# A change to a kernel

A Trainium2 kernel in raw Bass. Each change is traced through the code before it is run; then its result is given, and at the end why.

## The inputs

From the reference program:

~~~python
kernel_name = 'mk_rec_standalone_d1_rec_r8_511c1a'
~~~

The reference program's inputs, by name, type and shape:

~~~text
r_x_dense: float32 [512, 13]
r_x_sparse: int32 [512, 26]
L0_rec_emb_tables: float32 [26, 6250, 64]
L0_rec_w1: float32 [2002, 2002]
L0_rec_b1: float32 [2002]
L0_rec_w2: float32 [2002, 1]
L0_rec_b2: float32 [1]
~~~

## The kernel

This version passes the check below. Lines that stand in the diff are not repeated here, as marked.

~~~python
from contextlib import ExitStack
import concourse.bass as bass
from concourse import mybir
ALU = mybir.AluOpType
ACT = mybir.ActivationFunctionType
AX = mybir.AxisListType
F32 = mybir.dt.float32
F32R = mybir.dt.float32r
I32 = mybir.dt.int32
U32 = mybir.dt.uint32
P = 128
BATCH, DENSE, FIELDS, VOCAB, K = 512, 13, 26, 6250, 64
PAIRS = FIELDS * (FIELDS - 1) // 2
HID = DENSE + FIELDS * K + PAIRS
BT = BATCH // P
ZT = FIELDS // 2
ROWS_G = FIELDS * FIELDS
HALF = FIELDS // 2
BLOCK_A = [9, 9, 7]
INNER = [n * HALF for n in BLOCK_A]
IT = len(BLOCK_A)
DENSE_AT = 96
NT = ZT + IT
KROWS = [P] * ZT + INNER[:-1] + [DENSE_AT + DENSE + 1]
CHUNKS = [[(0, 502), (502, 500)], [(1002, 500), (1502, 500)]]
HALF_AT = [0, 1002]
HALF_W = [1002, 1000]
HW = max(HALF_W)
RAW = 5
HL = 5
GROUPS = P // 4
PER_BANK = 4
# ... lines 33 to 97 stand in the diff
            return ctx.enter_context(nc.sbuf_tensor(name, shape, dt))
        def sem(name):
            return ctx.enter_context(nc.semaphore(name))
        x_idx = sb("x_idx", [P, BT, FIELDS], I32)
        field_base = sb("field_base", [P, BT, FIELDS], I32)
        wrap = sb("wrap", [P, BT, FIELDS], F32)
        wrapped = sb("wrapped", [P, BT, FIELDS], F32)
        clamped = sb("clamped", [P, BT, FIELDS], F32)
        row_idx = sb("row_idx", [P, BT, FIELDS], U32)
        w_row_idx = sb("w_row_idx", [P, IT], U32)
        dense = sb("dense", [P, BT, DENSE + 1], F32)
        ones = sb("ones", [P, P], F32)
        ident = sb("ident", [P, P], F32)
# ... lines 111 to 117 stand in the diff
        w_in = sb("w_in", [P, IT, HID], F32)
        w_hi = sb("w_hi", [P, HL, HW], F32R)
        w_lo = sb("w_lo", [P, HL, HW], F32R)
        w2_all = sb("w2_all", [P, HID], F32)
        b2_all = sb("b2_all", [P, 1], F32)
        parts = sb("parts", [P, BT, 4], F32)
        logit = sb("logit", [P, BT], F32)
        result = sb("result", [P, BT], F32)
        bank = [ctx.enter_context(nc.psum_tensor(f"bank{n}", [P, 512], F32)) for n in range(8)]
        idx_landed = sem("idx_landed")
# ... lines 128 to 134 stand in the diff
        ones_ready = sem("ones_ready")
        ident_ready = sem("ident_ready")
        et_pad_ready = sem("et_pad_ready")
        x_in_zero = sem("x_in_zero")
        w_in_zero = sem("w_in_zero")
        dense_ones = sem("dense_ones")
        w_in_landed = sem("w_in_landed")
        e_landed = [sem(f"e_landed{t}") for t in range(ZT)]
        w_landed = [sem(f"w_landed{n}") for n in range(RAW)]
        dense_transposed = sem("dense_transposed")
        dense_copied = sem("dense_copied")
        e_transposed = sem("e_transposed")
        et0_ready = sem("et0_ready")
        et1_ready = sem("et1_ready")
        x_hi_ready = sem("x_hi_ready")
        x_split = sem("x_split")
        w_hi_ready = sem("w_hi_ready")
        w_split = sem("w_split")
# ... lines 153 to 189 stand in the diff
            return ET[64 * r:64 * r + 64, :, :, 2 * t + f].rearrange("k g s -> k s g")
        def gram_view(src, s):
            v = src[32 * s:32 * s + FIELDS, 0:PER_BANK * 4 * FIELDS]
            return v.rearrange("i (g s j) -> i g s j", g=PER_BANK, s=4)[:, :, s, :]
# ... lines 194 to 254 stand in the diff
            sp.wait_ge(out_stored, 16)
        @block.gpsimd
        def _(pool):
            nc.gpsimd.iota(field_base[:], [[0, BT], [VOCAB, FIELDS]], base=0, channel_multiplier=0)\
              .then_inc(base_ready, 1)
            nc.gpsimd.memset(ones[:], 1.0).then_inc(ones_ready, 1)
            pool.wait_ge(ones_ready, 1)
            nc.gpsimd.affine_select(out=ident[:], in_=ones[:], compare_op=ALU.is_equal, fill=0.0, base=0,
                                    pattern=[[-1, P]], channel_multiplier=1).then_inc(ident_ready, 1)
            pool.wait_ge(idx_ready, 1)
            for pair in range(2):
                for t in range(ZT):
                    if pair == 1:
                        pool.wait_ge(e_transposed, transposed_count(0, t))
                    for r in range(2):
                        for f in range(2):
                            at = row_idx[:, 2 * pair + r, 2 * t + f:2 * t + f + 1]
# ... lines 272 to 340 stand in the diff
            dve.wait_ge(idx_step, 1)
            nc.vector.tensor_tensor(wrapped[:], x_idx[:], wrap[:], ALU.add).then_inc(idx_step, 1)
            dve.wait_ge(idx_step, 2)
            nc.vector.tensor_scalar(clamped[:], wrapped[:], 0.0, float(VOCAB - 1), ALU.max, ALU.min)\
              .then_inc(idx_step, 1)
# ... lines 346 to 405 stand in the diff
            pe.wait_ge(ident_ready, 1)
            pe.wait_ge(dense_landed, 16)
            pe.wait_ge(dense_ones, 1)
# ... lines 409 to 462 stand in the diff
                    for m, (x, w) in enumerate(((xh, hi), (xh, lo), (xl, hi))):
                        for q, (at, width) in enumerate(CHUNKS[h]):
                            cols = slice(at - HALF_AT[h], at - HALF_AT[h] + width)
# ... lines 466 to 472 stand in the diff
    from concourse.bass_utils import run_bass_kernel_spmd
    triu = {}
    for i in range(FIELDS):
        for j in range(i + 1, FIELDS):
            triu[i, j] = DENSE + FIELDS * K + len(triu)
    w_rows = np.zeros((P, IT), np.uint32)
    a0 = 0
    for m, n in enumerate(BLOCK_A):
        for a in range(n):
            for d in range(HALF):
                i, j = divmod((FIELDS + 1) * (a0 + a) + d + 1, FIELDS)
                w_rows[a * HALF + d, m] = triu[min(i, j), max(i, j)]
        a0 += n
    arrays = {
        "x_dense": np.ascontiguousarray(r_x_dense), "x_sparse": np.ascontiguousarray(r_x_sparse),
        "emb": np.ascontiguousarray(L0_rec_emb_tables), "w1": np.ascontiguousarray(L0_rec_w1),
        "b1": np.ascontiguousarray(L0_rec_b1), "w2": np.ascontiguousarray(L0_rec_w2),
        "b2": np.ascontiguousarray(L0_rec_b2), "w_rows": w_rows,
    }
    nc = bacc.Bacc("TRN2", target_bir_lowering=False, num_devices=1)
# ... lines 493 to 498 stand in the diff
~~~

## The check

Each version is built for the chip and then run in the instruction-level simulator with its race detector on. The run must end, and the outputs must be finite and agree with the reference within bounds. A version can fail by a data race, a semaphore race, a deadlock, NaN or inf, wrong values, a read of memory that it has not written, or a refusal by the build. The simulator fills memory that was never written with NaN and refuses most reads of bytes that still belong to an earlier tile. The race detector takes semaphore waits and drains, with what follows from them, as order. Queue order serves between TensorE's matmuls and transposes, except in the row-tile case below; on another engine it does not order a compute instruction's write after an earlier compute instruction's read, whatever the distance. It also counts as data races, when nothing orders them, two engines on one PSUM bank and 32-partition quadrant, reads included; two matmuls from different row tiles of one tiling mode into one bank and quadrant; and two Pool instructions in which different Q7 cores both read or both write the same 16 partitions, the cores being counted from each operand's start partition. A wait on an engine's compute instruction covers its earlier compute instructions. Most reads of SBUF or PSUM bytes last written under another tensor's name are refused, padding included.

## Change 1, to the kernel above

~~~diff
--- before.py
+++ after.py
@@ -33,65 +33,88 @@
 ROUNDS = GROUPS // PER_BANK
 AUX = 6
 LEAD = 3
+WARM = 16
 FETCH = 7
-PIECES = ([(0, t, h) for t in range(NT) for h in (0, 1)] + [(1, t, 1) for t in range(NT)]
-          + [(2, t, 0) for t in range(NT)])
-CELLS = {(0, 0): [(0, 0), (1, 4)], (0, 1): [(0, 2)],
-         (1, 1): [(1, 0), (2, 4), (3, 2)],
-         (2, 0): [(2, 0), (3, 4)]}
+PIECES = ([(0, t, h) for t in range(ZT) for h in (0, 1)]
+          + [(0, t, h) for h in (1, 0) for t in range(ZT, NT)]
+          + [(1, t, 1) for t in range(NT)] + [(2, t, 0) for t in range(NT)])
+PIECE = {key: n for n, key in enumerate(PIECES)}
+CELLS = {(0, 0): {0: 0, 1: 4}, (0, 1): {0: 2},
+         (1, 1): {1: 0, 2: 4, 3: 2},
+         (2, 0): {2: 0, 3: 4}}
+RINGED = [n for n, (ph, t, h) in enumerate(PIECES) if t < ZT]
+def products(ph, t):
+    return [("product", PIECE[ph, t, h], bt) for h in ((0, 1) if ph == 0 else (2 - ph,)) for bt in CELLS[ph, h]]
+def inner_products(ph, h, bt):
+    return [("product", PIECE[ph, t, h], bt) for t in range(ZT, NT)]
+def mixed(a, b):
+    out = []
+    for n in range(max(len(a), len(b))):
+        out += a[n:n + 1] + b[n:n + 1]
+    return out
 def make_steps():
-    steps = []
-    piece = {key: n for n, key in enumerate(PIECES)}
-    def products(ph, t):
-        out = []
-        for h in ((0, 1) if ph == 0 else (2 - ph,)):
-            out += [("product", piece[ph, t, h], c) for c in range(len(CELLS[ph, h]))]
-        return out
-    def with_gram(parts, pair, rounds):
-        out = []
-        for n, part in enumerate(parts):
-            out.append(part)
-            if n < len(rounds):
-                out.append(("gram", pair, rounds[n]))
-        return out
-    steps += [("transpose", 0, 0), ("transpose", 0, 1)]
-    for t in range(ZT - 2):
-        steps += products(0, t) + [("transpose", 0, t + 2)]
-    steps += with_gram(products(0, ZT - 2) + products(0, ZT - 1), 0, range(6))
-    steps += [("gram", 0, 6), ("gram", 0, 7), ("bounce", 0), ("transpose", 1, 0)]
-    steps += [("inner", 0, m) for m in range(IT)]
-    for m in range(IT):
-        steps += products(0, ZT + m) + [("transpose", 1, 1 + m)]
-    for t in range(9):
-        steps += products(1, t) + [("transpose", 1, t + 4)]
-    steps += with_gram([s for t in (9, 10, 11) for s in products(1, t)], 1, range(ROUNDS))
-    steps += [("bounce", 1)] + products(1, 12) + [("inner", 1, m) for m in range(IT)]
-    for m in range(IT):
-        steps += products(1, ZT + m)
-    for t in range(NT):
-        steps += products(2, t)
+    def gram(bt):
+        return [("gram", bt, rnd) for rnd in range(ROUNDS)]
+    todo = [("transpose", 0, 0)]
+    for t in range(ZT - 1):
+        p = products(0, t)
+        todo += p[:-1] + [("transpose", 0, t + 1)] + p[-1:]
+    p = products(0, ZT - 1)
+    todo += p[:1] + gram(0) + [("bounce", 0)] + p[1:] + gram(1)
+    todo += [("bounce", 1), ("constants",), ("inner", 0)]
+    todo += mixed(inner_products(0, 1, 0) + inner_products(0, 0, 0), [("transpose", 1, t) for t in range(4)])
+    todo += [("inner", 1)] + mixed(inner_products(0, 0, 1), [("transpose", 1, t) for t in (4, 5)])
+    for t in range(7):
+        p = products(1, t)
+        todo += p[:-1] + [("transpose", 1, t + 6)] + p[-1:]
+    p = [s for t in range(7, ZT) for s in products(1, t)]
+    todo += mixed(p[:8], gram(2)) + [("bounce", 2)] + mixed(p[8:16], gram(3)) + [("bounce", 3), ("inner", 2)] + p[16:]
+    todo += inner_products(1, 1, 1) + inner_products(1, 1, 2) + [("inner", 3)] + inner_products(1, 1, 3)
+    todo += [s for t in range(NT) for s in products(2, t)]
+    steps, begun, split, loaded = [], 0, 0, 0
+    left = [len(CELLS[ph, h]) for ph, t, h in PIECES]
+    bounced = False
+    for step in todo:
+        if step[0] == "product":
+            begun = max(begun, step[1])
+        while True:
+            if (split < min(begun + LEAD, len(PIECES) - 1) + 1 and (split < HL or left[split - HL] == 0)
+                    and (bounced or split not in INNER_FIRST)
+                    and (split not in RINGED or RINGED.index(split) < loaded)):
+                steps.append(("split", split))
+                split += 1
+            elif (loaded < len(RINGED) and RINGED[loaded] <= begun + FETCH
+                  and (loaded < RAW or RINGED[loaded - RAW] < split)):
+                steps.append(("load", loaded))
+                loaded += 1
+            else:
+                break
+        steps.append(step)
+        if step[0] == "product":
+            left[step[1]] -= 1
+        bounced = bounced or step[0] == "bounce"
     return steps
+INNER_FIRST = [n for n, (ph, t, h) in enumerate(PIECES) if ph == 0 and t >= ZT]
 STEPS = make_steps()
-SPLITS = [(s[1], s[2] + (ZT if s[0] == "inner" else 0)) for s in STEPS if s[0] in ("transpose", "inner")]
 PRODUCTS = [s[1:] for s in STEPS if s[0] == "product"]
-LAST_CELL = {n: len(CELLS[ph, h]) for n, (ph, t, h) in enumerate(PIECES)}
-def split_count(pair, t):
-    return SPLITS.index((pair, t)) + 1
+TRANSPOSES = [s[1:] for s in STEPS if s[0] == "transpose"]
+SPLITS = [s for s in STEPS if s[0] in ("transpose", "inner")]
+GRAMS = [s[1:] for s in STEPS if s[0] == "gram"]
+AUX_USES = [[s for s in STEPS if s[0] in ("transpose", "gram") and s[2] % 2 == b] for b in range(2)]
+COMPLETE = {}
+for _k, (_n, _bt) in enumerate(PRODUCTS):
+    if PIECES[_n][1] == NT - 1:
+        COMPLETE[_k] = (PIECES[_n][0], CELLS[PIECES[_n][0], PIECES[_n][2]][_bt])
+DRAINS = list(COMPLETE.values())
+def split_count(bt, t):
+    return SPLITS.index(("transpose", bt // 2, t) if t < ZT else ("inner", bt)) + 1
 def transposed_count(pair, t):
-    return [s for s in STEPS if s[0] == "transpose"].index(("transpose", pair, t)) + 1
-def products_through(n, cell=None):
-    return PRODUCTS.index((n, LAST_CELL[n] - 1 if cell is None else cell)) + 1
-def aux_before(step):
-    uses = {0: [("dense",)], 1: []}
-    for s in STEPS:
-        if s == step:
-            break
-        if s[0] == "transpose":
-            uses[s[2] % 2].append(s)
-        if s[0] == "gram":
-            uses[0].append(s)
-            uses[1].append(s)
-    return uses
+    return TRANSPOSES.index((pair, t)) + 1
+def gram_count(bt, rnd, b=None):
+    through = GRAMS[:GRAMS.index((bt, rnd)) + 1]
+    return len([g for g in through if b is None or g[1] % 2 == b])
+def products_through(n):
+    return max(k for k, p in enumerate(PRODUCTS) if p[0] == n) + 1
 def build(nc, x_dense, x_sparse, emb, w1, b1, w2, b2, w_rows, out, gram_dram):
     with ExitStack() as ctx:
         def sb(name, shape, dt):
@@ -111,7 +134,7 @@
         E = sb("E", [P, ZT, 2, 2, K], F32)
         ET = sb("ET", [P, GROUPS, 4, 32], F32)
         G = sb("G", [P, FIELDS, P], F32)
-        x_in = sb("x_in", [P, 2, IT, 2 * P], F32)
+        x_in = sb("x_in", [P, BT, IT, P], F32)
         x_hi = sb("x_hi", [P, NT, BATCH], F32R)
         x_lo = sb("x_lo", [P, NT, BATCH], F32R)
         w_raw = sb("w_raw", [P, RAW, HW], F32)
@@ -128,7 +151,7 @@
         base_ready = sem("base_ready")
         idx_step = sem("idx_step")
         idx_ready = sem("idx_ready")
-        small_landed = sem("small_landed")
+        w_row_idx_landed = sem("w_row_idx_landed")
         bias_landed = sem("bias_landed")
         consts_landed = sem("consts_landed")
         dense_landed = sem("dense_landed")
@@ -153,37 +176,28 @@
         products_done = sem("products_done")
         drained = sem("drained")
         gram_done = sem("gram_done")
-        g0_copied = sem("g0_copied")
-        g1_copied = sem("g1_copied")
+        g_copied = [sem(f"g_copied{b}") for b in range(2)]
         g_stored = sem("g_stored")
-        x_in_landed = sem("x_in_landed")
+        x_in_landed = [sem(f"x_in_landed{bt}") for bt in range(BT)]
         logit_ready = sem("logit_ready")
         result_ready = sem("result_ready")
         out_stored = sem("out_stored")
         emb_rows = emb.rearrange("f v k -> (f v) k")
-        gram_store = [gram_dram[pair].rearrange("(i j) b -> i j b", i=FIELDS) for pair in range(2)]
         z_rows = w1[DENSE:DENSE + FIELDS * K, :].rearrange("(t p) n -> t p n", p=P)
-        ring = {}
-        for n, (ph, t, h) in enumerate(PIECES):
-            if t < ZT:
-                ring[n] = len(ring)
         def w_source(n):
             ph, t, h = PIECES[n]
             if t < ZT:
-                return w_raw[0:P, ring[n] % RAW, 0:HALF_W[h]]
+                return w_raw[0:P, RINGED.index(n) % RAW, 0:HALF_W[h]]
             return w_in[0:KROWS[t], t - ZT, HALF_AT[h]:HALF_AT[h] + HALF_W[h]]
         def w_parts(n):
             ph, t, h = PIECES[n]
             return (w_hi[0:KROWS[t], n % HL, 0:HALF_W[h]], w_lo[0:KROWS[t], n % HL, 0:HALF_W[h]])
         def x_parts(pair, t):
             b = slice(2 * pair * P, (2 * pair + 2) * P)
-            return x_hi[0:KROWS[t], t, b], x_lo[0:KROWS[t], t, b]
-        def wait_w(eng, n):
-            if PIECES[n][1] < ZT:
-                eng.wait_ge(w_landed[ring[n] % RAW], 16 * (ring[n] // RAW + 1))
-            else:
-                eng.wait_ge(w_in_landed, 16 * IT)
-                eng.wait_ge(bias_landed, 32)
+            return x_hi[:, t, b], x_lo[:, t, b]
+        def x_inner_parts(bt):
+            b = slice(bt * P, (bt + 1) * P)
+            return x_hi[:, ZT:NT, b], x_lo[:, ZT:NT, b]
         def et_view(src, r, f):
             return src[64 * f:64 * f + 64, r * P:(r + 1) * P].rearrange("k (s g) -> k s g", s=4)
         def et_place(r, t, f):
@@ -194,61 +208,46 @@
         def gram_place(r, s, rnd):
             v = G[32 * r:32 * r + FIELDS, :, 32 * s + PER_BANK * rnd:32 * s + PER_BANK * (rnd + 1)]
             return v.rearrange("i j g -> i g j")
-        first_use = {}
-        last_use = {}
-        for k, (n, c) in enumerate(PRODUCTS):
-            ph, t, h = PIECES[n]
-            bt, b0 = CELLS[ph, h][c]
-            if t == 0:
-                first_use[k] = (ph, b0)
-            if t == NT - 1:
-                last_use[k] = (ph, b0)
-        drain_order = [last_use[k] for k in sorted(last_use)]
         block = ctx.enter_context(nc.Block())
         @block.sync
         def _(sp):
             sp.dma_start(x_idx[:], x_sparse.rearrange("(p t) f -> p t f", t=BT)).then_inc(idx_landed, 16)
-            def load(n):
-                if n not in ring:
-                    return
-                ph, t, h = PIECES[n]
-                if ring[n] >= RAW:
-                    before = next(m for m in ring if ring[m] == ring[n] - RAW)
-                    sp.wait_ge(w_split, before + 1)
-                sp.dma_start(w_source(n), z_rows[t, :, HALF_AT[h]:HALF_AT[h] + HALF_W[h]])\
-                  .then_inc(w_landed[ring[n] % RAW], 16)
-            for n in range(FETCH):
-                load(n)
-                if n == 1:
-                    sp.wait_ge(w_in_zero, 1)
-                    last = NT - 1 - ZT
-                    sp.dma_start(w_in[DENSE_AT:DENSE_AT + DENSE, last, :], w1[0:DENSE, :])\
-                      .then_inc(bias_landed, 16)
-                    sp.dma_start(w_in[DENSE_AT + DENSE:DENSE_AT + DENSE + 1, last, :],
-                                 b1.rearrange("(a n) -> a n", a=1)).then_inc(bias_landed, 16)
             for step in STEPS:
-                if step[0] == "product" and step[2] == 0 and step[1] + FETCH < len(PIECES):
-                    load(step[1] + FETCH)
+                if step[0] == "load":
+                    m = step[1]
+                    ph, t, h = PIECES[RINGED[m]]
+                    if m == 2:
+                        sp.wait_ge(e_landed[0], 64)
+                    if m >= RAW:
+                        sp.wait_ge(w_split, RINGED[m - RAW] + 1)
+                    sp.dma_start(w_source(RINGED[m]), z_rows[t, :, HALF_AT[h]:HALF_AT[h] + HALF_W[h]])\
+                      .then_inc(w_landed[m % RAW], 16)
+                    if m == RAW - 1:
+                        sp.wait_ge(w_in_zero, 1)
+                        sp.dma_start(w_in[DENSE_AT:DENSE_AT + DENSE, IT - 1, :], w1[0:DENSE, :])\
+                          .then_inc(bias_landed, 16)
+                        sp.dma_start(w_in[DENSE_AT + DENSE:DENSE_AT + DENSE + 1, IT - 1, :],
+                                     b1.rearrange("(a n) -> a n", a=1)).then_inc(bias_landed, 16)
+                if step[0] == "constants":
+                    sp.dma_start(w2_all[:], w2.rearrange("n o -> (o n)").partition_broadcast(P))\
+                      .then_inc(consts_landed, 16)
+                    sp.dma_start(b2_all[:], b2.partition_broadcast(P)).then_inc(consts_landed, 16)
                 if step[0] == "bounce":
-                    pair = step[1]
-                    sp.wait_ge(g0_copied, ROUNDS * (pair + 1))
-                    sp.wait_ge(g1_copied, ROUNDS * (pair + 1))
-                    for r in range(2):
-                        sp.dma_start(gram_store[pair][:, :, r * P:(r + 1) * P], G[32 * r:32 * r + FIELDS])\
-                          .then_inc(g_stored, 16)
-                    sp.wait_ge(g_stored, 32 * (pair + 1))
-                    sp.wait_ge(x_in_zero, 1)
+                    bt = step[1]
+                    r = bt % 2
+                    for b in range(2):
+                        sp.wait_ge(g_copied[b], gram_count(bt, ROUNDS - 1, b))
+                    sp.dma_start(gram_dram[bt].rearrange("(i j) b -> i j b", i=FIELDS), G[32 * r:32 * r + FIELDS])\
+                      .then_inc(g_stored, 16)
+                    sp.wait_ge(g_stored, 16 * (bt + 1))
+                    if bt == 0:
+                        sp.wait_ge(x_in_zero, 2)
                     a0 = 0
-                    for m in range(IT):
-                        n = BLOCK_A[m]
-                        lo = (FIELDS + 1) * a0 + 1
-                        rows = gram_dram[pair, lo:lo + n * (FIELDS + 1), :] if m < IT - 1 else None
-                        if rows is None:
-                            lead = gram_dram[pair, lo - 1:lo - 1 + n * (FIELDS + 1), :]
-                            src = lead.rearrange("(a d) b -> a d b", a=n)[:, 1:1 + HALF, :]
-                        else:
-                            src = rows.rearrange("(a d) b -> a d b", a=n)[:, 0:HALF, :]
-                        sp.dma_start(x_in[0:INNER[m], pair, m, :], src).then_inc(x_in_landed, 16)
+                    for m, n in enumerate(BLOCK_A):
+                        flat = gram_dram[bt, (FIELDS + 1) * a0:(FIELDS + 1) * (a0 + n), :]
+                        sp.dma_start(x_in[0:INNER[m], bt, m, :],
+                                     flat.rearrange("(a d) b -> a d b", a=n)[:, 1:1 + HALF, :])\
+                          .then_inc(x_in_landed[bt], 16)
                         a0 += n
             sp.wait_ge(result_ready, 1)
             sp.dma_start(out.rearrange("(p t) o -> p (t o)", t=BT), result[:]).then_inc(out_stored, 16)
@@ -272,69 +271,65 @@
                             nc.gpsimd.indirect_dma_start(
                                 out=E[:, t, r, f, :], out_offset=None, in_=emb_rows,
                                 in_offset=bass.IndirectOffsetOnAxis(ap=at, axis=0)).then_inc(e_landed[t], 16)
-                    if pair == 0 and t == ZT // 2:
-                        pool.wait_ge(small_landed, 16)
-                        pool.wait_ge(w_in_zero, 1)
-                        for m in range(IT):
-                            nc.gpsimd.indirect_dma_start(
-                                out=w_in[0:INNER[m], m, :], out_offset=None, in_=w1,
-                                in_offset=bass.IndirectOffsetOnAxis(ap=w_row_idx[0:INNER[m], m:m + 1], axis=0))\
-                              .then_inc(w_in_landed, 16)
+                if pair == 0:
+                    pool.wait_ge(w_row_idx_landed, 16)
+                    pool.wait_ge(w_in_zero, 1)
+                    for m in range(IT):
+                        nc.gpsimd.indirect_dma_start(
+                            out=w_in[0:INNER[m], m, :], out_offset=None, in_=w1,
+                            in_offset=bass.IndirectOffsetOnAxis(ap=w_row_idx[0:INNER[m], m:m + 1], axis=0))\
+                          .then_inc(w_in_landed, 16)
         @block.scalar
         def _(act):
-            act.dma_start(dense[:, :, 0:DENSE], x_dense.rearrange("(p t) d -> p t d", t=BT),
-                          ).then_inc(dense_landed, 16)
-            act.dma_start(w_row_idx[:], w_rows).then_inc(small_landed, 16)
-            act.dma_start(w2_all[:], w2.rearrange("n o -> (o n)").partition_broadcast(P)).then_inc(consts_landed, 16)
-            act.dma_start(b2_all[:], b2.partition_broadcast(P)).then_inc(consts_landed, 16)
-            def split_w(n):
-                wait_w(act, n)
-                if n >= HL:
-                    act.wait_ge(products_done, products_through(n - HL))
-                nc.scalar.copy(w_parts(n)[0], w_source(n)).then_inc(w_hi_ready, 1)
-            for n in range(LEAD):
-                split_w(n)
+            act.dma_start(dense[:, :, 0:DENSE], x_dense.rearrange("(p t) d -> p t d", t=BT))\
+               .then_inc(dense_landed, 16)
+            act.dma_start(w_row_idx[:], w_rows).then_inc(w_row_idx_landed, 16)
             act.wait_ge(dense_transposed, 1)
             act.wait_ge(x_in_zero, 1)
             nc.scalar.copy(x_in[DENSE_AT:DENSE_AT + DENSE + 1, :, IT - 1, :],
-                           bank[AUX][0:DENSE + 1, :].rearrange("p (a b) -> p a b", a=2)).then_inc(dense_copied, 1)
-            nx = ntr = ngr = 0
+                           bank[AUX][0:DENSE + 1, :].rearrange("p (a b) -> p a b", a=BT)).then_inc(dense_copied, 1)
             for step in STEPS:
-                if step[0] == "product" and step[2] == 0 and step[1] + LEAD < len(PIECES):
-                    split_w(step[1] + LEAD)
+                if step[0] == "split":
+                    n = step[1]
+                    if PIECES[n][1] < ZT:
+                        m = RINGED.index(n)
+                        act.wait_ge(w_landed[m % RAW], 16 * (m // RAW + 1))
+                    else:
+                        act.wait_ge(w_in_landed, 16 * IT)
+                        act.wait_ge(bias_landed, 32)
+                    if n >= HL:
+                        act.wait_ge(products_done, products_through(n - HL))
+                    nc.scalar.copy(w_parts(n)[0], w_source(n)).then_inc(w_hi_ready, 1)
                 if step[0] == "transpose":
                     pair, t = step[1:]
                     src = bank[AUX + t % 2]
-                    ntr += 1
-                    act.wait_ge(e_transposed, ntr)
-                    if pair == 1 and t == 0:
-                        act.wait_ge(gram_done, ROUNDS)
+                    act.wait_ge(e_transposed, transposed_count(pair, t))
+                    nc.scalar.copy(x_parts(pair, t)[0], src[:, 0:2 * P]).then_inc(x_hi_ready, 1)
+                    if pair == 1:
+                        act.wait_ge(gram_done, gram_count(1, ROUNDS - 1))
                     for f in range(2):
-                        nc.scalar.copy(et_place(0, t, f), et_view(src, 0, f)).then_inc(et0_ready, 1)
-                    nc.scalar.copy(x_parts(pair, t)[0], src[:, 0:2 * P]).then_inc(x_hi_ready, 1)
-                if step[0] == "gram":
-                    ngr += 1
-                    act.wait_ge(gram_done, ngr)
-                    if step[2] == 0 and step[1] == 1:
-                        act.wait_ge(g_stored, 32)
+                        last = nc.scalar.copy(et_place(0, t, f), et_view(src, 0, f))
+                    last.then_inc(et0_ready, 1)
+                if step[0] == "gram" and step[2] % 2 == 0:
+                    bt, rnd = step[1:]
+                    act.wait_ge(gram_done, gram_count(bt, rnd))
+                    if bt >= 2:
+                        act.wait_ge(g_stored, 16 * (bt - 1))
                     for s in range(4):
-                        last = nc.scalar.copy(gram_place(0, s, step[2]), gram_view(bank[AUX], s))
-                    last.then_inc(g0_copied, 1)
+                        last = nc.scalar.copy(gram_place(bt % 2, s, rnd), gram_view(bank[AUX + rnd % 2], s))
+                    last.then_inc(g_copied[rnd % 2], 1)
                 if step[0] == "inner":
-                    pair, m = step[1:]
-                    act.wait_ge(x_in_landed, 16 * IT * (pair + 1))
-                    if m == IT - 1:
+                    bt = step[1]
+                    act.wait_ge(x_in_landed[bt], 16 * IT)
+                    act.wait_ge(x_in_zero, 2)
+                    if bt == 0:
                         act.wait_ge(dense_copied, 1)
-                    nc.scalar.copy(x_parts(pair, ZT + m)[0], x_in[0:KROWS[ZT + m], pair, m, :])\
-                      .then_inc(x_hi_ready, 1)
+                    nc.scalar.copy(x_inner_parts(bt)[0], x_in[:, bt, :, :]).then_inc(x_hi_ready, 1)
             act.wait_ge(logit_ready, 1)
             act.wait_ge(consts_landed, 32)
             nc.scalar.activation(result[:], logit[:], ACT.Sigmoid, bias=b2_all[:, 0:1]).then_inc(result_ready, 1)
         @block.vector
         def _(dve):
-            nc.vector.memset(x_in[64:P, :, IT - 1, :], 0.0).then_inc(x_in_zero, 1)
-            nc.vector.memset(w_in[64:P, IT - 1, :], 0.0).then_inc(w_in_zero, 1)
-            nc.vector.memset(ET[:, :, :, FIELDS:32], 0.0).then_inc(et_pad_ready, 1)
             nc.vector.memset(dense[:, :, DENSE:DENSE + 1], 1.0).then_inc(dense_ones, 1)
             dve.wait_ge(idx_landed, 16)
             nc.vector.tensor_scalar(wrap[:], x_idx[:], 0.0, float(VOCAB), ALU.is_lt, ALU.mult).then_inc(idx_step, 1)
@@ -346,60 +341,54 @@
             dve.wait_ge(idx_step, 3)
             dve.wait_ge(base_ready, 1)
             nc.vector.tensor_tensor(row_idx[:], clamped[:], field_base[:], ALU.add).then_inc(idx_ready, 1)
-            def split_w(n):
-                dve.wait_ge(w_hi_ready, n + 1)
-                hi, lo = w_parts(n)
-                nc.vector.tensor_tensor(lo, w_source(n), hi.bitcast(F32), ALU.subtract).then_inc(w_split, 1)
-            def drain(k):
-                n, c = PRODUCTS[k]
-                ph, t, h = PIECES[n]
-                bt, b0 = CELLS[ph, h][c]
-                dve.wait_ge(products_done, k + 1)
-                for q, (at, width) in enumerate(CHUNKS[h]):
-                    nc.vector.scalar_tensor_tensor(
-                        out=bank[b0 + q][:, 0:width], in0=bank[b0 + q][:, 0:width], scalar=0.0,
-                        in1=w2_all[:, at:at + width], op0=ALU.max, op1=ALU.mult,
-                        accum_out=parts[:, bt, 2 * h + q:2 * h + q + 1]).then_inc(drained, 1)
-            for n in range(LEAD):
-                split_w(n)
-            nx = ngr = k = 0
+            nc.vector.memset(x_in[64:P, :, IT - 1, :], 0.0).then_inc(x_in_zero, 1)
+            nc.vector.memset(x_in[96:P, :, 0:IT - 1, :], 0.0).then_inc(x_in_zero, 1)
+            nc.vector.memset(w_in[64:P, IT - 1, :], 0.0).then_inc(w_in_zero, 1)
+            nc.vector.memset(ET[:, :, :, FIELDS:32], 0.0).then_inc(et_pad_ready, 1)
             for step in STEPS:
-                if step[0] == "product":
-                    if step[2] == 0 and step[1] + LEAD < len(PIECES):
-                        split_w(step[1] + LEAD)
-                    if k in last_use:
-                        if k == min(last_use):
-                            dve.wait_ge(consts_landed, 32)
-                        drain(k)
-                    k += 1
+                if step[0] == "split":
+                    n = step[1]
+                    dve.wait_ge(w_hi_ready, n + 1)
+                    hi, lo = w_parts(n)
+                    nc.vector.tensor_tensor(lo, w_source(n), hi.bitcast(F32), ALU.subtract).then_inc(w_split, 1)
                 if step[0] == "transpose":
                     pair, t = step[1:]
-                    nx += 1
-                    dve.wait_ge(x_hi_ready, nx)
+                    dve.wait_ge(x_hi_ready, SPLITS.index(step) + 1)
+                    dve.wait_ge(et0_ready, transposed_count(pair, t))
                     hi, lo = x_parts(pair, t)
                     nc.vector.tensor_tensor(lo, bank[AUX + t % 2][:, 0:2 * P], hi.bitcast(F32), ALU.subtract)\
                       .then_inc(x_split, 1)
-                    if pair == 1 and t == 0:
-                        dve.wait_ge(gram_done, ROUNDS)
+                    if pair == 1:
+                        dve.wait_ge(gram_done, gram_count(1, ROUNDS - 1))
                     for f in range(2):
-                        nc.vector.tensor_copy(et_place(1, t, f), et_view(bank[AUX + t % 2], 1, f))\
-                          .then_inc(et1_ready, 1)
-                if step[0] == "gram":
-                    ngr += 1
-                    dve.wait_ge(gram_done, ngr)
-                    if step[2] == 0 and step[1] == 1:
-                        dve.wait_ge(g_stored, 32)
+                        last = nc.vector.tensor_copy(et_place(1, t, f), et_view(bank[AUX + t % 2], 1, f))
+                    last.then_inc(et1_ready, 1)
+                if step[0] == "gram" and step[2] % 2 == 1:
+                    bt, rnd = step[1:]
+                    dve.wait_ge(gram_done, gram_count(bt, rnd))
+                    if bt >= 2:
+                        dve.wait_ge(g_stored, 16 * (bt - 1))
                     for s in range(4):
-                        last = nc.vector.tensor_copy(gram_place(1, s, step[2]), gram_view(bank[AUX + 1], s))
-                    last.then_inc(g1_copied, 1)
+                        last = nc.vector.tensor_copy(gram_place(bt % 2, s, rnd), gram_view(bank[AUX + rnd % 2], s))
+                    last.then_inc(g_copied[rnd % 2], 1)
                 if step[0] == "inner":
-                    pair, m = step[1:]
-                    nx += 1
-                    dve.wait_ge(x_hi_ready, nx)
-                    hi, lo = x_parts(pair, ZT + m)
-                    nc.vector.tensor_tensor(lo, x_in[0:KROWS[ZT + m], pair, m, :], hi.bitcast(F32), ALU.subtract)\
+                    bt = step[1]
+                    dve.wait_ge(x_hi_ready, SPLITS.index(step) + 1)
+                    hi, lo = x_inner_parts(bt)
+                    nc.vector.tensor_tensor(lo, x_in[:, bt, :, :], hi.bitcast(F32), ALU.subtract)\
                       .then_inc(x_split, 1)
-            dve.wait_ge(drained, 2 * len(drain_order))
+                if step[0] == "product" and PIECES[step[1]][1] == NT - 1:
+                    n, bt = step[1:]
+                    ph, t, h = PIECES[n]
+                    if (ph, CELLS[ph, h][bt]) == DRAINS[0]:
+                        dve.wait_ge(consts_landed, 32)
+                    dve.wait_ge(products_done, PRODUCTS.index((n, bt)) + 1)
+                    for q, (at, width) in enumerate(CHUNKS[h]):
+                        cell = bank[CELLS[ph, h][bt] + q][:, 0:width]
+                        nc.vector.scalar_tensor_tensor(
+                            out=cell, in0=cell, scalar=0.0, in1=w2_all[:, at:at + width], op0=ALU.max,
+                            op1=ALU.mult, accum_out=parts[:, bt, 2 * h + q:2 * h + q + 1]).then_inc(drained, 1)
+            dve.wait_ge(drained, 2 * len(DRAINS))
             nc.vector.tensor_reduce(logit[:], parts[:], AX.X, ALU.add).then_inc(logit_ready, 1)
         @block.tensor
         def _(pe):
@@ -409,54 +398,49 @@
             for bt in range(BT):
                 last = nc.tensor.transpose(bank[AUX][0:DENSE + 1, bt * P:(bt + 1) * P], dense[:, bt, :], ident[:])
             last.then_inc(dense_transposed, 1)
-            seen = [0] * ZT
-            def wait_aux(step, b):
-                before = aux_before(step)[b]
-                if not before:
-                    return
-                s = before[-1]
-                if s[0] == "dense":
-                    pe.wait_ge(dense_copied, 1)
-                elif s[0] == "transpose":
-                    pe.wait_ge(et1_ready, 2 * transposed_count(s[1], s[2]))
+            for n in range(WARM):
+                nc.tensor.matmul(bank[0][:, 0:P], ident[:], ones[:], start=True, stop=True)
+            def wait_aux(step):
+                uses = AUX_USES[step[2] % 2]
+                n = uses.index(step)
+                if n == 0:
+                    if step[2] % 2 == 0:
+                        pe.wait_ge(dense_copied, 1)
+                elif uses[n - 1][0] == "transpose":
+                    pe.wait_ge(et1_ready, transposed_count(*uses[n - 1][1:]))
                 else:
-                    pe.wait_ge((g0_copied, g1_copied)[b], ROUNDS * s[1] + s[2] + 1)
-            k = 0
+                    pe.wait_ge(g_copied[step[2] % 2], gram_count(*uses[n - 1][1:], b=step[2] % 2))
             for step in STEPS:
                 if step[0] == "transpose":
                     pair, t = step[1:]
                     pe.wait_ge(e_landed[t], 64 * (pair + 1))
-                    wait_aux(step, t % 2)
-                    dst = bank[AUX + t % 2]
+                    wait_aux(step)
                     for r in range(2):
-                        last = nc.tensor.transpose(dst[:, r * P:(r + 1) * P],
+                        last = nc.tensor.transpose(bank[AUX + t % 2][:, r * P:(r + 1) * P],
                                                    E[:, t, r, :, :].rearrange("p f k -> p (f k)"), ident[:])
                     last.then_inc(e_transposed, 1)
                 if step[0] == "gram":
-                    pair, rnd = step[1:]
-                    wait_aux(step, 0)
-                    wait_aux(step, 1)
+                    bt, rnd = step[1:]
+                    r = bt % 2
+                    wait_aux(step)
                     if rnd == 0:
-                        pe.wait_ge(et0_ready, FIELDS * (pair + 1))
-                        pe.wait_ge(et1_ready, FIELDS * (pair + 1))
-                        if pair == 0:
+                        pe.wait_ge((et0_ready, et1_ready)[r], ZT * (bt // 2 + 1))
+                        if bt == 0:
                             pe.wait_ge(et_pad_ready, 1)
                     for q in range(PER_BANK):
-                        for r in range(2):
-                            e = ET[64 * r:64 * r + 64, PER_BANK * rnd + q]
-                            last = nc.tensor.matmul(
-                                bank[AUX + r][:, q * 4 * FIELDS:(q + 1) * 4 * FIELDS],
-                                e.rearrange("k s f -> k (s f)"), e[:, :, 0:FIELDS], start=True, stop=True)
+                        e = ET[64 * r:64 * r + 64, PER_BANK * rnd + q]
+                        last = nc.tensor.matmul(
+                            bank[AUX + rnd % 2][:, q * 4 * FIELDS:(q + 1) * 4 * FIELDS],
+                            e.rearrange("k s f -> k (s f)"), e[:, :, 0:FIELDS], start=True, stop=True)
                     last.then_inc(gram_done, 1)
                 if step[0] == "product":
-                    n, c = step[1:]
+                    n, bt = step[1:]
                     ph, t, h = PIECES[n]
-                    bt, b0 = CELLS[ph, h][c]
-                    if c == 0:
-                        pe.wait_ge(w_split, n + 1)
-                    pe.wait_ge(x_split, split_count(bt // 2, t))
+                    b0 = CELLS[ph, h][bt]
+                    pe.wait_ge(w_split, n + 1)
+                    pe.wait_ge(x_split, split_count(bt, t))
                     if t == 0 and ph > 0:
-                        pe.wait_ge(drained, 2 * (drain_order.index((ph - 1, b0)) + 1))
+                        pe.wait_ge(drained, 2 * (DRAINS.index((ph - 1, b0)) + 1))
                     hi, lo = w_parts(n)
                     xh = x_hi[0:KROWS[t], t, bt * P:(bt + 1) * P]
                     xl = x_lo[0:KROWS[t], t, bt * P:(bt + 1) * P]
@@ -466,7 +450,6 @@
                             last = nc.tensor.matmul(bank[b0 + q][:, 0:width], x, w[:, cols],
                                                     start=(t == 0 and m == 0), stop=(t == NT - 1 and m == 2))
                     last.then_inc(products_done, 1)
-                    k += 1
 def kernel(r_x_dense, r_x_sparse, L0_rec_emb_tables, L0_rec_w1, L0_rec_b1, L0_rec_w2, L0_rec_b2):
     import numpy as np
     import concourse.bacc as bacc
@@ -493,6 +476,6 @@
     args = [nc.dram_tensor(name, a.shape, mybir.dt.from_np(a.dtype), kind="ExternalInput").ap()
             for name, a in arrays.items()]
     out = nc.dram_tensor("out", (BATCH, 1), F32, kind="ExternalOutput").ap()
-    gram_dram = nc.dram_tensor("gram_dram", (2, ROWS_G, 2 * P), F32, kind="Internal").ap()
+    gram_dram = nc.dram_tensor("gram_dram", (BT, ROWS_G, P), F32, kind="Internal").ap()
     build(nc, *args, out, gram_dram)
     return run_bass_kernel_spmd(nc, [arrays], core_ids=[0]).results[0]["out"]
~~~

### Trace

1. Hunks in diff order.
- Constants and scheduler: `WARM`, a new `PIECES` order, `CELLS` keyed by batch tile, `make_steps` now emitting "load" and "split" steps, and helper counts rewritten.
- Buffers: `x_in` becomes [P, BT, IT, P]. `small_landed` is renamed. `g_copied` and `x_in_landed` become lists.
- `x_parts` takes all partitions; `x_inner_parts` is new.
- SP: loads follow steps, there is an `e_landed[0]` wait, constants move here, and there is one bounce per batch tile.
- Pool: the `w_in` gathers move after the pair 0 gathers.
- ACT: it runs the split steps, the even gram rounds, and inner copies of [128,3,128].
- DVE: memsets come after the index chain, there is a second `x_in` memset, it takes the odd gram rounds, and drains are inline.
- PE: 16 warm matmuls into `bank[0]`, a new `wait_aux`, and gram per batch tile in bank 6 + rnd%2.
- `gram_dram` becomes (BT, 676, 128).

2. Can the list order deadlock? Every engine walks `STEPS`, so a cycle needs a wait on a later step. Before the first transpose, `begun`=0: load 0, split 0, load 1, split 1, load 2, split 2, load 3, split 3, then loads 4 to 7. Load 5 needs `RINGED[0]` = 0 < split = 4. SP's wait there is `w_split` ≥ 1, an earlier step. Load 2 waits `e_landed[0]` ≥ 64, which Pool produces from the index chain alone. Load 4 waits `w_in_zero`, set by DVE before it enters `STEPS`.

3. Middle of the list. `PIECES` 0–25 are t<13 in phase 0, 26–28 are h=1 inner, 29–31 are h=0 inner, 32–47 are phase 1, and 48–63 are phase 2. Product (24,0) is followed by gram 0 and bounce 0. Piece 26 may be split only after that bounce. At (24,1) splits 26 and 27 go out, since left[21] and left[22] are 0. At (25,0) split 28 follows, so product 26 finds its weights. With `begun`=31, split 34 needs left[29]=0, but bt 1 still owes piece 29. It is postponed until (29,1) is done, and product 34 comes much later.

4. End of phase 1. Pieces 45, 46, 47 are used by bt 1, then 2, then 3. Splits 48 and 49 need left[43] and left[44], both zero. Split 50 needs left[45], zero after (45,3). Product 48 needs only split 48, so nothing sticks. Piece 48 is ring entry 39 and is allowed from `begun`=41 with `RINGED[34]`=40 < split. Each split waits `products_through(n - HL)`, the last use of the slot, and all of those products are earlier by `left[split - HL] == 0`.

5. Transposes, inners and bounces. transpose(0,t+1) stands before product t+1. Pair 1 tiles 0–5 come before phase 1 and t+6 inside it, so all 13 precede gram 2, where `et0_ready` ≥ 26. inner 0 follows bounce 0, inner 1 follows bounce 1, inner 2 follows bounce 2 and inner 3 follows bounce 3. Each stands before the inner products of its batch tile. The constants step stands before the first drain. No backward wait appears.

6. Could two engines meet on an auxiliary bank? In a transpose ACT copies x_hi and then both ET pieces. DVE waits `et0_ready` ≥ `transposed_count` before its first read of the bank. PE's next use waits `et1_ready`, whose last increment follows that wait. Even gram rounds are in bank 6 and read only by ACT; odd rounds are in bank 7 and read only by DVE. `wait_aux` takes the previous use of the same bank: gram (1,0) waits `g_copied[0]` ≥ 4, and (0,6) is the fourth even round. The first use of bank 6 waits `dense_copied`; bank 7 is fresh.

7. Row tiles. Even bt gram reads ET 0:64 and odd bt reads 64:128, and both now write the same banks and quadrants. Could bt 0 round 6 and bt 1 round 0 be in flight together? `g_copied[0]` ≥ 4 is an ACT completion after that matmul, so they are ordered. Inside a round only one row tile is used. The four q outputs are 104 columns each, 416 in all, and each is a single-matmul group. Clearing bank bits with `start=True` therefore harms nothing, as the Trainium skill's PSUM page describes (bits cleared, data kept).

8. Warm matmuls. They write `bank[0][:, 0:128]` from `ident` and `ones`. PE has waited `ident_ready`, and Pool waited `ones_ready` before making it. The first product in bank 0 has start=True on the same queue, so the old value is dropped.

9. Product banks and drains. The drain order is (0,2), (0,0), (0,4), (1,0), (1,4), (1,2), (2,0), (2,4). Phase 1 bt 1 in bank 0 waits `drained` ≥ 4, bt 2 in bank 4 waits 6, and bt 3 in bank 2 waits 2. Phase 2 waits 8 and 10. The last DVE wait is 16 = 2·8. `parts` gets h0 for bt 0,1 (phase 0) and 2,3 (phase 2), and h1 for bt 0 (phase 0) and 1–3 (phase 1). All 16 columns are written.

10. Unwritten bytes in `x_in`. The inner copy now takes all 128 partitions. For m = 0,1 the DMA writes 0:117 and the memset 96:128. For m = 2 the DMA writes 0:91, the memset 64:128, and dense 96:110. Every row is covered. SP waits `x_in_zero` ≥ 2 before the first overwrite, and ACT waits the same before reading. The dense copy needs only the first memset, which covers its m = 2 rows; both increments come from DVE in order. Starts 64 and 96 span 64 and 32 partitions. DVE's read follows `x_hi_ready`, which follows all of these.

11. Values. The source row in `gram_dram` is 27·(a0+a)+1+d, the same expression as in `w_rows`. The last block slices 486 to 675, within 676. `G[32r:32r+26]` is [26,26,128] and matches the rearranged store. The dense view splits 512 columns as 4×128 by batch tile, as `x_in[..., bt, ...]` now expects.

12. Reuse of G and ET. bt 2 waits `g_stored` ≥ 16 (store 0) and bt 3 waits 32 (store 1), and SP waits for each store before issuing the next. ET rewriting in pair 1 waits `gram_done` ≥ 16, all grams of bt 0 and 1. Pad zeros reach PE through `et_pad_ready`.

13. Semaphore ambiguity. `e_landed[0]` ≥ 64 on SP: could pair 1 gathers fill it? They wait `e_transposed`, which PE gives only after 64 was reached. `x_in_landed[bt]` is waited at the full 48 of its three DMAs, `w_in_landed` at 48, and `consts_landed` at 32. The skill's DMA page asks for the full count, and these are full counts. The raw ring's next load waits `w_split`, after both readers.

14. Weighing. No fault was found. `x_in` keeps its size at 1536 floats per partition. The riskiest new access is the odd-tile gram writing banks that another row tile just wrote; it is closed by `pe.wait_ge(g_copied[step[2] % 2], gram_count(...))`. The forecast is a pass.

Verdict before the run: it passes the check (chance of passing: 88 in 100).

### Result

The version passed the check.

## Why change 1 passed

A near version failed with a semaphore race:

~~~text
SemaphoreRace: SP (I-118) increments semaphore 148:x_in_landed from 48 to 64 and is not ordered after Activation (I-719)'s wait for it >= 48, which can be met by SP (I-109) (incremented it to 16), SP (I-110) (incremented it to 32), SP (I-111) (incremented it to 48) and also by SP (I-110) (incremented it to 32), SP (I-111) (incremented it to 48) and this update: on hardware the wait may pass after either.
~~~

From that version to this one:

~~~diff
--- before.py
+++ after.py
@@ -179,5 +179,5 @@
         g_copied = [sem(f"g_copied{b}") for b in range(2)]
         g_stored = sem("g_stored")
-        x_in_landed = sem("x_in_landed")
+        x_in_landed = [sem(f"x_in_landed{bt}") for bt in range(BT)]
         logit_ready = sem("logit_ready")
         result_ready = sem("result_ready")
@@ -248,5 +248,5 @@
                         sp.dma_start(x_in[0:INNER[m], bt, m, :],
                                      flat.rearrange("(a d) b -> a d b", a=n)[:, 1:1 + HALF, :])\
-                          .then_inc(x_in_landed, 16)
+                          .then_inc(x_in_landed[bt], 16)
                         a0 += n
             sp.wait_ge(result_ready, 1)
@@ -321,5 +321,5 @@
                 if step[0] == "inner":
                     bt = step[1]
-                    act.wait_ge(x_in_landed, 16 * IT * (bt + 1))
+                    act.wait_ge(x_in_landed[bt], 16 * IT)
                     act.wait_ge(x_in_zero, 2)
                     if bt == 0:
~~~

The easiest place to break is the hand-off of `x_in`. The changed list runs gram 0, bounce 0, gram 1, bounce 1, and only then `("inner", 0)`. SP's second bounce waits `g_copied` and `g_stored`, none of which ACT's inner 0 wait precedes. Bounce 1's DMAs can therefore be in flight while ACT still waits for bounce 0.

In the near version all of them incremented one `x_in_landed`. The message shows an Activation wait for 48 that I-109, I-110 and I-111 can meet, or I-110, I-111 and I-118. The wait is likely inner 0, and I-118 likely bounce 1's first DMA. Batch tile 0's data could then be read before I-109 landed.

Here `.then_inc(x_in_landed[bt], 16)` gives each semaphore exactly three increments, and `act.wait_ge(x_in_landed[bt], 16 * IT)` needs all 48. Nothing else can fill the count.

The kernel before the change kept one semaphore safely. Its second bounce waited `g0_copied` at 16, which ACT reached only after its pair 0 inner waits.

The deciding rule is in the message. The Trainium skill's DMA page, on why a DMA increments by 16, gives the same hazard for DMAs in flight on one semaphore.

On a chip. No chip run of this version is shown, and a pass in the simulator leaves that open.

The trace in hindsight. Step 13 touches the deciding place: `x_in_landed[bt]` is "waited at the full 48 of its three DMAs". Its reason is too thin, since it leans on "these are full counts". The near version's waits, `16 * IT * (bt + 1)`, were full cumulative counts too and raced. What closes it is that each semaphore has only three increments; step 5 records that inner 0 follows bounce 0, but not that bounce 1 comes before inner 0. Step 14 ranks the row-tile reuse of the gram banks highest instead. One premise is too wide: step 2 says that every engine walks `STEPS`, but Pool does not. It runs its own loop over `pair` and `t`, so its waits on `e_transposed`, `w_row_idx_landed` and `w_in_zero` need their own check against a cycle. The pass settles the checker's view of list order, auxiliary banks and `x_in` coverage.

To carry over. When a reordering lets a second batch of DMAs be issued before the consumer has waited for the first, check whether both increment one semaphore. A full cumulative count is not enough unless the later increments are ordered after the earlier wait or after the increments that it counted, or each batch has its own semaphore.
